# A change to a kernel

A Trainium2 kernel in raw Bass. Each change is traced through the code before it is run; then its result is given, and at the end why.

## The inputs

The reference program's inputs, by name, type and shape:

~~~text
x: float32 [32, 128, 128]
ctx_1024: float32 [32, 128, 128]
mask_BxS2_bf1: bool [32, 128]
mask_BxS_ik0: int32 [32, 128]
L0_xattn_Wq: float32 [128, 128]
L0_xattn_bq: float32 [128]
L0_xattn_Wk: float32 [128, 128]
L0_xattn_bk: float32 [128]
L0_xattn_Wv: float32 [128, 128]
L0_xattn_bv: float32 [128]
L0_xattn_Wo: float32 [128, 128]
L0_xattn_bo: float32 [128]
L0_ffn_w_gate: float32 [128, 8]
L0_ffn_w1: float32 [8, 128, 512]
L0_ffn_w2: float32 [8, 512, 128]
L1_xattn_Wq: float32 [128, 1024]
L1_xattn_Wkv: float32 [128, 2048]
L1_xattn_Wout: float32 [1024, 128]
L1_xattn_bout: float32 [128]
L1_ffn_w1: float32 [128, 512]
L1_ffn_b1: float32 [512]
L1_ffn_w2: float32 [512, 128]
L1_ffn_b2: float32 [128]
~~~

## The kernel

This version passes the check below. Parts that the changes do not touch are left out, as marked.

~~~python
import concourse.bass as bass
from concourse import mybir
from contextlib import ExitStack
FP32 = mybir.dt.float32
FP32R = mybir.dt.float32r
BF16 = mybir.dt.bfloat16
U8 = mybir.dt.uint8
U32 = mybir.dt.uint32
I32 = mybir.dt.int32
ALU = mybir.AluOpType
ACT = mybir.ActivationFunctionType
AXX = mybir.AxisListType.X
NB = 32
P = 128
NH = 16
G = 4
NU = NH // G
DH0 = P // NH
DH1 = 64
INNER = NH * DH1
PAIRS = INNER // P
NE = 8
HC = 4
# ... lines 24 to 33 left out
    for _ in range(3):
# ... lines 35 to 39 left out
def over_steps(engine, step, first, last, ahead, behind=2, between=None):
# ... lines 41 to 55 left out
def exists(m):
    return not isinstance(m, int) or 0 <= m < NB
def loads(m, p):
    return 8 * (m - p) + 16
def is_first(n):
    return isinstance(n, int) and n == -1
def wait(engine, semaphore, value):
    if isinstance(value, int) and value <= 0:
        return
    engine.wait_ge(semaphore, value)
def build(nc, x, ctx_in, mask_keys, mask_queries, wq0, bq0, wk0, bk0, wv0, bv0, wo0, bo0,
          gate_w, moe_w1, moe_w2, wq1, wkv1, wout1, bout1, ffn_w1, ffn_b1, ffn_w2, ffn_b2, out, c_dram, xs, ys):
    ctx = ExitStack()
    with ctx:
        def sb(name, shape, dt=FP32):
# ... lines 71 to 76 stand in the diff
        Y_BANK = (bank[4], bank[5], bank[6], bank[4])
        M_BANK, M2_BANK = bank[7], bank[5]
        O_BANK = bank[4][:, 3 * P:4 * P]
        ident = sb("ident", [P, P])
        ones3 = sb("ones3", [P, P], BF16)
# ... lines 82 to 87 left out
        upper = sb("upper", [P, P], BF16)
        onesb = sb("onesb", [P, P], BF16)
        zero = sb("zero", [P, P])
        X = sb("X", [P, NB, P])
        nat0 = sb("nat0", [P, 4, P])
        wqkT = sb("wqkT", [P, 2, P])
        wv0T = sb("wv0T", [P, P])
        wo0T = sb("wo0T", [P, P])
# ... lines 96 to 100 left out
        brow = sb("brow", [P, 4, P], BF16)
# ... lines 102 to 112 left out
        wv1 = sb("wv1", [P, INNER])
        wout = sb("wout", [P, PAIRS, P])
        gw = sb("gw", [P, NE])
# ... lines 116 to 118 left out
        f2 = sb("f2", [P, HC, P])
# ... lines 120 to 124 left out
        XN = sb("XN", [P, 2, P])
        CX = sb("CX", [P, 2, P])
        XCT = sb("XCT", [P, 2, 2, P])
        QF = sb("QF", [P, 2, NU, P])
        HF = sb("HF", [P, 2, NU, P])
        QS = sb("QS", [P, 2, NU, P], FP32R)
        QC, KC, PARTS = QF[:, 0, 0, :], QF[:, 1, 0, :], HF[:, 0, :, :]
# ... lines 132 to 140 stand in the diff
        rden = sb("rden", [P, 2, NH])
        PR = sb("PR", [P, NU, G * P])
        PTC = w1[:, 0:NU, :]
        PT0 = [YT[:, g // 2, PAIRS + 4 * (g % 2):PAIRS + 4 * (g % 2) + 4, :].rearrange("p j s -> p (j s)") for g in range(NU)]
        XND = sb("XND", [P, P])
        XDT = sb("XDT", [P, P])
        H = sb("H", [P, 2, HC, P])
# ... lines 148 to 151 left out
        chosen = sb("chosen", [P, NE], BF16)
# ... lines 153 to 169 left out
        XL, XT, YB = (PR[:, k, 0:TILE].rearrange("p (h s) -> p h s", h=2) for k in range(3))
        gidx = sb("gidx", [P, 2, 2], U32)
        GY = QF[:, 0, :, :].rearrange("p (a i) s -> p a i s", a=2)
        acc = QF[:, 1, 0:2, :]
        ld_bias, ld_mask, ld_w0, ld_w1, ld_ffn = (sem(s) for s in ("ld_bias", "ld_mask", "ld_w0", "ld_w1", "ld_ffn"))
        ld_bqk, ld_gate, ld_x0, ld_x1, ld_x2, ld_x3, ld_mk, ld_w2, ld_mq = (
            sem(s) for s in ("ld_bqk", "ld_gate", "ld_x0", "ld_x1", "ld_x2", "ld_x3", "ld_mk", "ld_w2", "ld_mq"))
        const_ready, pool_self, dve_self = (sem(s) for s in ("const_ready", "pool_self", "dve_self"))
# ... lines 178 to 184 stand in the diff
            counts = [(s, v if isinstance(v, int) else engine.to_reg(v)) for s, v in counts]
            engine.wait_ge(const_ready, 1)
            for s, v in counts:
                wait(engine, s, v)
# ... lines 189 to 196 stand in the diff
        mix = names("mix", "idx g0 g1 first done")
        d = names("d", "stat var veps rstd xn tr xct h hr y x")
# ... lines 199 to 219 left out
        def norm_alone_stats(dve, s, prev, m):
            wait_apart(dve, (prev, m + 1))
            nc.vector.bn_stats(stats[:, 2, :], X[:, bass.ds(m, 1), :].rearrange("p o d -> p (o d)")).then_inc(s["stat"], 1)
            wait_apart(dve, (s["stat"], m + 1), (s["rstd"], m))
            nc.vector.bn_aggr(mv[:, 2, :], stats[:, 2, :]).then_inc(s["var"], 1)
        def norm_alone_apply(dve, s, m):
            wait(dve, s["rstd"], m + 1)
            wait(dve, s["tr"], m)
            if s is rt:
                wait(dve, s["kept"], m)
            nc.vector.tensor_scalar(XND[:], X[:, bass.ds(m, 1), :].rearrange("p o d -> p (o d)"), mv[:, 2, 0:1],
                                    rstd[:, 2, :], ALU.subtract, ALU.mult).then_inc(s["xn"], 1)
# ... lines 232 to 238 left out
        def scale_pool(pool, s, m, p, g):
            wait(pool, s["rd"], NU * m + g + 1)
            unit = PR[:, g, :].rearrange("p (j k) -> p j k", j=G)
            nc.gpsimd.tensor_tensor(unit, unit, rden[:, p, G * g:G * g + G].unsqueeze(2).broadcast_to([P, G, P]),
                                    ALU.mult).then_inc(s["nm"], 1)
        def diagonal(p):
            first = VZ[:, p, 0:1, 0:DH0]
            return bass.AP(first.tensor, first.offset, [first.ap[0], [2 * DH1 + DH0, PAIRS], [DH1, 2], [1, DH0]])
# ... lines 247 to 256 stand in the diff
            for src, i in ((wq0, 0), (wk0, 1)):
                sp.dma_start(nat0[:, i, :], src).then_inc(ld_w0, 16)
            def early_loads(n):
                if n == -3:
                    for i, src in enumerate((bq0, bk0)):
                        sp.dma_start(bqk[:, i:i + 1], src.unsqueeze(1)).then_inc(ld_bqk, 16)
                    sp.dma_start(mk_bc[:, 0:4 * P], flat_mask[0:4 * P].partition_broadcast(P)).then_inc(ld_mask, 16)
# ... lines 264 to 269 stand in the diff
                if n == 0:
                    sp.dma_start(X[:, 8:14, :], x_v[:, 8:14, :]).then_inc(ld_x2, 16)
                if n == 1:
                    sp.dma_start(X[:, 14:20, :], x_v[:, 14:20, :]).then_inc(ld_x2, 16)
# ... lines 274 to 278 left out
            def late_loads(k):
                if k == 0:
                    sp.dma_start(X[:, 26:, :], x_v[:, 26:, :]).then_inc(ld_x3, 16)
                if k in (0, 2):
                    half = 4 * (k // 2)
                    sp.dma_start(w1[:, half:half + 4, :], moe_w1[half:half + 4].rearrange("e d h -> d e h")).then_inc(ld_ffn, 16)
                if k in (1, 3):
                    half = 4 * (k // 2)
# ... lines 287 to 292 left out
                if k == 2:
                    sp.dma_start(f1[:], ffn_w1).then_inc(ld_ffn, 16)
                    sp.dma_start(f2[:], ffn_w2.rearrange("(c p) d -> p c d", p=P)).then_inc(ld_ffn, 16)
                if k == 3:
# ... lines 297 to 304 stand in the diff
                    if isinstance(n, int) and m < 2:
                        sp.wait_ge(bd_zeroed, m + 1)
                    wait_apart(sp, (a["kw"], 16 * (m + 1)), (a["s"], NU * (m - 1)))
                    for j in range(G):
                        rows = spread(1 - p, 1).rearrange("(g j x) s -> j x g s", g=NU, j=G)[j]
                        sp.dma_start(KBD[32 * j:32 * j + 32, 1 - p, :, j, :].bitcast(FP32), rows).then_inc(a["bd"], 16)
# ... lines 311 to 317 left out
                if exists(n + 2):
                    m = n + 2
                    wait_apart(sp, (a["kl"], m + 1), (a["bd"], 16 * G * (m - 1)))
                    sp.dma_start(spread(p, 1).rearrange("(c o i) s -> c o i s", o=2, i=2),
                                 PARTS[:, 0:2, :].unsqueeze(1).broadcast_to([P, 2, 2, P])).then_inc(a["kw"], 16)
                    wait_apart(sp, (a["ql"], m + 1), (a["qs"], 16 * (m - 1)))
# ... lines 324 to 329 stand in the diff
                    for r in range(3):
                        sp.dma_start(brow[r:r + 1, :, :], brow_b[0:1, :, r, :]).then_inc(rows_moved, 16)
# ... lines 332 to 345 left out
            for e in range(NE):
                shift = sp.value_load(row_shift[0:1, e:e + 1], min_val=0, max_val=e * REGION)
                with sp.Fori(starts[e], starts[e + 1]) as t:
                    row = nc.s_assert_within(t * TILE + shift, e * REGION, e * REGION + NB * P)
                    wait_apart(sp, (b["tr"], t))
                    sp.dma_start(XL, xs[bass.ds(row, TILE), :].rearrange("(p h) d -> p h d", h=2)).then_inc(b["xl"], 16)
            total = starts[NE]
# ... lines 353 to 361 stand in the diff
                        sp.dma_start(c_rows[DH1 * half:DH1 * half + 3, 1 - p, :], c_dram[n + 1]).then_inc(c[f"mask{1 - p}"], 16)
                if exists(n - 2):
                    wait(sp, d["x"], n - 1)
                    sp.dma_start(out[n - 2], acc[:, p, :]).then_inc(out_stored[p], 16)
            over_steps(sp, step1, -2, NB + 1, 3)
            sp.wait_ge(out_stored[0], 8 * NB)
            sp.wait_ge(out_stored[1], 8 * NB)
        @block.gpsimd
        def _(pool):
# ... lines 371 to 451 left out
        def _(act):
# ... lines 453 to 455 left out
            def read_xct(s, m, p, both, free_sem, free_count):
                M_BANK = M2_BANK if s is a else bank[7]
                act.wait_ge(s["tr"], m + 1)
                wait(act, free_sem, free_count)
                k = 2 if both else 1
                nc.scalar.activation(XCT[:, p, 0:k, :], M_BANK[:, 0:k * P].rearrange("p (k s) -> p k s", k=k),
                                     ACT.Copy).then_inc(s["xct"], 1)
            def exponentials(s, m, p, g):
                wait_apart(act, (s["mx"], NU * m + g + 1), (s["t"], NU * (m - 1) + g + 1))
                for j in range(G):
                    h = G * g + j
                    last = nc.scalar.activation(PR[:, g, j * P:(j + 1) * P], S_BANK[g % 2][:, j * P:(j + 1) * P], ACT.Exp,
                                                bias=nmx[:, p, h:h + 1], accum_out=den[:, p, h:h + 1])
                last.then_inc(s["e"], 1)
            def read_PT(s, m, g):
# ... lines 471 to 506 stand in the diff
            act.wait_ge(rows_zeroed, 3)
            act.wait_ge(rt["counts"], 1)
# ... lines 509 to 512 left out
            with act.Fori(0, total) as t:
                for k in range(2):
                    act.wait_ge(b[f"h{k}"], t + 1)
                    act.wait_ge(b[f"y{k}"], t)
# ... lines 517 to 534 stand in the diff
                if exists(n - 1):
                    read_PT(c, n - 1, 3)
                if exists(n):
                    exponentials(c, n, p, 2)
                if exists(n - 1):
                    read_heads(0)
# ... lines 541 to 552 stand in the diff
            chain = [0]
            def link(ins):
# ... lines 555 to 606 left out
            def row_max(s, m, p, g):
                dve.wait_ge(s["s"], NU * m + g + 1)
                nc.vector.tensor_reduce(nmx[:, p, G * g:G * g + G], S_BANK[g % 2][:].rearrange("p (j k) -> p j k", j=G),
                                        AXX, ALU.max, negate=True).then_inc(s["mx"], 1)
# ... lines 611 to 613 left out
            def read_PT(s, m, g):
                dve.wait_ge(s["t"], NU * m + g + 1)
                wait(dve, s["pv"], NU * (m - 1) + g + 1)
                nc.vector.tensor_copy(PTC[:, g, :] if s is c else PT0[g], T_BANK[g % 2][:]).then_inc(s["pt0"], 1)
            def step0(n, p):
                q, l = 1 - p, n + 2
                if isinstance(n, int):
                    weights_and_masks(n)
                if exists(n):
                    row_max(a, n, p, 0)
# ... lines 624 to 631 stand in the diff
                    wait(dve, rt["place"], n - 3)
# ... lines 633 to 640 stand in the diff
                    bias_rows()
                if exists(l):
                    dve.wait_ge(a["kq"], l + 1)
                    nc.vector.scalar_tensor_tensor(KC, bank[4][:, 0:P], bqk[:, 1:2], mk_bc[:, bass.ds(l * P, P)],
                                                   ALU.add, ALU.mult).then_inc(a["kc"], 1)
                    wait(dve, a["qh"], l)
# ... lines 647 to 653 stand in the diff
                    nc.vector.tensor_copy(PARTS[:, 0, :].bitcast(FP32R), KC).then_inc(a["kh"], 1)
                    dve.wait_ge(a["kh"], l + 1)
                    nc.vector.tensor_tensor(PARTS[:, 1, :].bitcast(FP32R), KC, PARTS[:, 0, :], ALU.subtract).then_inc(a["kl"], 1)
# ... lines 657 to 664 stand in the diff
                if exists(n - 4):
                    wait(dve, rt["picked"], n - 3)
                    nc.vector.tensor_reduce(slot_f[:, :, bass.ds(n - 4, 1)].rearrange("p k o -> p (k o)"), picked[:], AXX,
                                            ALU.add).then_inc(rt["slots"], 1)
                if exists(n - 3):
                    wait_apart(dve, (rt["lgc"], n - 2))
                    nc.vector.max(top8[:], lgs[:]).then_inc(rt["top8"], 1)
# ... lines 672 to 706 stand in the diff
                    dve.wait_ge(a["o"], n)
                    xrow = X[:, bass.ds(n - 1, 1), :].rearrange("p o d -> p (o d)")
                    nc.vector.tensor_tensor(xrow, M2_BANK[:, 0:P], xrow, ALU.add).then_inc(a["x"], 1)
            over_steps(dve, step0, -3, NB + 3, 3, 4, late_inputs)
            dve.wait_ge(rt["slots"], NB)
            dve.wait_ge(rt["next"], NB)
# ... lines 713 to 754 left out
            def step1(n, p):
# ... lines 756 to 787 left out
                    nc.vector.tensor_copy(XDT[:], bank[7][:, 0:P]).then_inc(d["xct"], 1)
# ... lines 789 to 799 left out
                if exists(n - 2):
                    dve.wait_ge(d["h"], n - 1)
                    wait(dve, d["y"], n - 2)
                    for k in range(HC):
                        last = nc.vector.tensor_scalar(H[:, 0, k, :], bank[4][:, k * P:(k + 1) * P], fb1[:, k:k + 1], 0.0,
                                                       ALU.add, ALU.max)
                    last.then_inc(d["hr"], 1)
                if exists(n):
                    sums_reciprocal(c, n, p, 3)
# ... lines 809 to 826 stand in the diff
            mm = nc.tensor.matmul
            pe.wait_ge(const_ready, 1)
            pe.wait_ge(ld_w0, 32)
            for i in range(2):
                last = nc.tensor.transpose(bank[1][:, i * P:(i + 1) * P], nat0[:, i, :], ident[:])
            last.then_inc(set_pe, 1)
# ... lines 833 to 845 left out
            def transpose_in(s, m, p, both, m_free, m_count):
                M_BANK = M2_BANK if s is a else bank[7]
                pe.wait_ge(s["xn"], m + 1)
                if both:
                    pe.wait_ge(s[f"ctx{p}"], loads(m, p))
                wait(pe, m_free, m_count)
                last = nc.tensor.transpose(M_BANK[:, 0:P], XN[:, p, :], ident[:])
                if both:
                    last = nc.tensor.transpose(M_BANK[:, P:2 * P], CX[:, p, :], ident[:])
                last.then_inc(s["tr"], 1)
            def transpose_unit(s, m, g):
                wait(pe, s["e"] if s is a else s["nm"], NU * m + g + 1)
                wait(pe, s[f"pt{g % 2}"], 2 * m + g // 2)
                for j in range(G):
                    last = nc.tensor.transpose(T_BANK[g % 2][:, j * P:(j + 1) * P], PR[:, g, j * P:(j + 1) * P], ident[:])
                last.then_inc(s["t"], 1)
            def step0(n, p):
# ... lines 863 to 865 left out
                def scores(m, p, g):
                    waits = [(a["e"], NU * m + g - 1)]
                    if g == 0:
                        waits += [(a["qs"], 16 * (m + 1)), (a["bd"], 16 * G * (m + 1))]
                    wait_apart(pe, *waits)
                    mm(S_BANK[g % 2][:].rearrange("p (j k) -> p j k", j=G), ones3[:],
                       mk_rows[:, bass.ds(m * P, P)].unsqueeze(1).broadcast_to([P, G, P]), start=True, stop=False,
# ... lines 873 to 943 stand in the diff
                pe.wait_ge(b["xl"], t * 16 + 16)
                for k in range(2):
                    last = nc.tensor.transpose(bank[2][:, k * P:(k + 1) * P], XL[:, k, :], ident[:])
                last.then_inc(b["tr"], 1)
# ... lines 948 to 950 left out
            for e in range(NE):
                with pe.Fori(starts[e], starts[e + 1]) as t:
                    pe.wait_ge(b["xt"], t + 1)
                    for k in range(2):
                        pe.wait_ge(b[f"hr{k}"], t)
                        for i in range(HC):
                            last = mm(bank[k][:, i * P:(i + 1) * P], w1[:, e, i * P:(i + 1) * P], XT[:, k, :], start=True, stop=True)
                        last.then_inc(b[f"h{k}"], 1)
                    transpose_tile(t + 1)
                    for k in range(2):
                        pe.wait_ge(b[f"hr{k}"], t + 1)
                        pe.wait_ge(b[f"yc{k}"], t)
                        for i in range(HC):
                            last = mm(bank[4 + k][:, 0:P], H[:, k, i, :], w2[:, e, i, :], start=(i == 0), stop=(i == HC - 1))
                        last.then_inc(b[f"y{k}"], 1)
            total = starts[NE]
            pe.wait_ge(wq_scaled, 1)
# ... lines 968 to 988 stand in the diff
                                  XCT[:, q, 1 - g // 2, :], start=True, stop=True)
                    last.then_inc(c["y"], 1)
                def scores(m, p, pair):
                    wait(pe, c["yc"], NU * m + NU)
                    wait(pe, c["e"], NU * m + 2 * pair)
                    if pair == 0:
                        pe.wait_ge(c[f"mask{p}"], 2 * loads(m, p))
                    for j in range(G):
                        chunk = G * pair + j
                        for r in range(2):
                            half = slice(DH1 * r, DH1 * r + DH1)
                            mm(S_BANK[r][:, j * P:(j + 1) * P], QT1[half, p, chunk, :], KT1[half, p, chunk, :], start=(j == 0),
                               stop=False, skip_group_check=True)
                    for r in range(2):
                        half = slice(DH1 * r, DH1 * r + DH1)
                        mm(S_BANK[r][:], c_rows[half, p, :], ones_row[half, :], start=False, stop=True,
                           skip_group_check=True).then_inc(c["s"], 1)
                def values(m, p, pair):
# ... lines 1007 to 1017 stand in the diff
                            last = mm(bank[5 + pair][half, j * P:(j + 1) * P], V1[:, p, 2 * (G * pair + j) + r, :],
                                      PTC[:, 2 * pair + r, j * P:(j + 1) * P], start=True, stop=True)
                            if j == G - 1:
                                last.then_inc(c["pv"], 1)
                if exists(n):
                    scores(n, p, 0)
                if exists(m):
# ... lines 1025 to 1027 left out
                    transpose_in(c, m, q, True, *((c["xct"], m) if isinstance(n, int) and n < 1 else (c["x"], n - 1)))
                if exists(n - 1):
                    transpose_unit(c, n - 1, 2)
                    transpose_unit(c, n - 1, 3)
# ... lines 1032 to 1037 stand in the diff
                        pe.wait_ge(c["xct"], m + 1)
                    else:
                        wait(pe, c["x"], min(n - 1, NB))
# ... lines 1041 to 1080 stand in the diff
        "L1_xattn_Wq", "L1_xattn_Wkv", "L1_xattn_Wout", "L1_xattn_bout", "L1_ffn_w1", "L1_ffn_b1", "L1_ffn_w2", "L1_ffn_b2"]
def kernel(**inputs):
# ... lines 1083 to 1094 left out
        args.append(nc.dram_tensor(name, (rows, P), FP32, kind="Internal").ap())
# ... lines 1096 to 1098 left out
~~~

## The check

Each version is built for the chip and then run in the instruction-level simulator with its race detector on. The run must end, and the outputs must be finite and agree with the reference within bounds. A version can fail by a data race, a semaphore race, a deadlock, NaN or inf, wrong values, a read of memory that it has not written, or a refusal by the build. The simulator fills memory that was never written with NaN and refuses most reads of bytes that still belong to an earlier tile.

## Change 1, to the kernel above

~~~diff
--- before.py
+++ after.py
@@ -71,6 +71,7 @@
             return ctx.enter_context(nc.sbuf_tensor(name, shape, dt))
         def sem(name):
             return ctx.enter_context(nc.semaphore(name))
+        v_dram = nc.dram_tensor("second_layer_values", (NB, P, INNER), FP32, kind="Internal").ap()
         ctx.enter_context(nc.allow_non_contiguous_dma(reason="small bias and weight layouts"))
         bank = [ctx.enter_context(nc.psum_tensor(f"bank{i}", [P, 512], FP32)) for i in range(8)]
         S_BANK, T_BANK = bank[0:2], bank[2:4]
@@ -132,9 +133,11 @@
         KBD = sb("KBD", [P, 2, NU, G, P], FP32R)
         wide = sb("wide", [P, 2 * 2 * PAIRS, P])
         XK = wide[:, 0:2, :]
+        V_OUT = wide[:, PAIRS:2 * PAIRS, :].rearrange("p k s -> p (k s)")
         V1 = wide[:, 0:2 * PAIRS, :].rearrange("p (a k) s -> p a (k s)", a=2).rearrange("p a (h d) -> p a h d", h=NH)
         OT = wide[:, 2 * PAIRS:, :].rearrange("p (a k) s -> p a k s", a=2)
         OT0 = sb("OT0", [P, 2, P])
+        RTS = sb("RTS", [P, P])
         RB = sb("RB", [P, P])
         nmx = sb("nmx", [P, 2, NH])
         den = sb("den", [P, 2, NH])
@@ -178,7 +181,7 @@
         set_pe, set_copy, rows_moved, bd_zeroed = (sem(s) for s in ("set_pe", "set_copy", "rows_moved", "bd_zeroed"))
         rows_zeroed = sem("rows_zeroed")
         c_ready, c_stored = (sem(s) for s in ("c_ready", "c_stored"))
-        wq_scaled = sem("wq_scaled")
+        wq_scaled, ld_kv = sem("wq_scaled"), sem("ld_kv")
         wo_strips = sem("wo_strips")
         parts_ready, out_stored = sem("parts_ready"), [sem("out_stored0"), sem("out_stored1")]
         def wait_apart(engine, *counts):
@@ -189,8 +192,8 @@
         def names(prefix, words):
             return {w: sem(f"{prefix}_{w}") for w in words.split()}
         common = "stat var veps rstd xn ctx0 ctx1 tr xct "
-        a = names("a", common + "kq v0 qc qh ql kc kh kl kw qw vc qs bd s mx e rd rb t pt0 pt1 pv oT rt oN o x")
-        c = names("c", common + "mask0 mask1 v vc y yc s mx e rd nm t pt0 pt1 pv oT o x")
+        a = names("a", common + "kq v0 qc qh ql kc kh kl kw qw vc qs bd s mx e rd rb t pt0 pt1 pv rt rts oN o x pj pjv vst")
+        c = names("c", common + "mask0 mask1 v0 v1 y yc s mx e rd nm t pt0 pt1 pv oT o x")
         rt = names("rt", "stat var veps rstd xn kept tr xct lg lgc top8 topi tope hot chosen cnt place next picked slots "
                          "placed sc0 sc1 zeroed counts tiles final gap egap")
         b = names("b", "xl tr xt h0 h1 hr0 hr1 y0 y1 yc0 yc1 st")
@@ -247,10 +250,6 @@
         def spread(m_parity, operand):
             base = 2 * 4 * P * m_parity + 4 * P * operand
             return ys[base:base + 4 * P, :]
-        def slots(n, p):
-            q = 1 - p
-            return [((n, p, k), (n - 1, q, k + 2) if k < 2 else (n, p, k - 2), (n - 1, q, k + 1) if k < 3 else (n, p, 0))
-                    for k in range(NU)]
         @block.sync
         def _(sp):
             sp.dma_start(X[:, 0:2, :], x_v[:, 0:2, :]).then_inc(ld_x0, 16)
@@ -264,6 +263,7 @@
                     sp.dma_start(mk3[:], flat_mask.partition_broadcast(3)).then_inc(ld_mask, 16)
                     for src, i in ((wv0, 2), (wo0, 3)):
                         sp.dma_start(nat0[:, i, :], src).then_inc(ld_w2, 16)
+                    sp.dma_start(wv1[:], wkv1[:, INNER:]).then_inc(ld_kv, 16)
                     sp.dma_start(gw[:], gate_w).then_inc(ld_gate, 16)
                 if n == -1:
                     sp.dma_start(mk_bc[:, 4 * P:12 * P], flat_mask[4 * P:12 * P].partition_broadcast(P)).then_inc(ld_mk, 16)
@@ -297,8 +297,7 @@
                     for t, src in ((wqk1[:, 0, :], wq1), (wqk1[:, 1, :], wkv1[:, 0:INNER])):
                         sp.dma_start(t, src).then_inc(ld_w1, 16)
                 if k == 4:
-                    for t, src in ((wv1[:], wkv1[:, INNER:]), (wout[:], wout1.rearrange("(c p) d -> p c d", p=P))):
-                        sp.dma_start(t, src).then_inc(ld_w1, 16)
+                    sp.dma_start(wout[:], wout1.rearrange("(c p) d -> p c d", p=P)).then_inc(ld_w1, 16)
             def step0(n, p):
                 if exists(n + 1):
                     m = n + 1
@@ -324,6 +323,9 @@
                     for o in range(2):
                         sp.dma_start(spread(p, 0).rearrange("(c o i) s -> o c i s", o=2, i=2)[o],
                                      PARTS[:, 2 + o, :].unsqueeze(1).broadcast_to([P, 2, P])).then_inc(a["qw"], 16)
+                if exists(n + 1):
+                    wait_apart(sp, (a["pjv"], 2 * n + 4))
+                    sp.dma_start(v_dram[n + 1], V_OUT).then_inc(a["vst"], 16)
                 if isinstance(n, int) and n == -2:
                     sp.wait_ge(rows_zeroed, 1)
                     sp.wait_ge(parts_ready, 1)
@@ -353,9 +355,13 @@
             wait_apart(sp, (b["tr"], total))
             sp.dma_start(XL, xs[0:TILE, :].rearrange("(p h) d -> p h d", h=2)).then_inc(b["xl"], 16)
             wait_apart(sp, (b["xl"], total * 16 + 16))
+            sp.wait_ge(a["vst"], 16 * NB)
             def step1(n, p):
                 if exists(n + 2):
                     load_ctx(sp, c, n + 2, p)
+                if exists(n):
+                    wait(sp, c["pv"], NU * (n - 1))
+                    sp.dma_start(V1[:, p, :, :].rearrange("p h d -> p (h d)"), v_dram[n]).then_inc(c[f"v{p}"], 16)
                 if exists(n + 1):
                     wait(sp, c["s"], NU * n)
                     for half in range(2):
@@ -471,36 +477,44 @@
                 act.wait_ge(s["t"], NU * m + g + 1)
                 wait(act, s["pv"], NU * (m - 1) + g + 1)
                 nc.scalar.activation(PTC[:, g, :] if s is c else PT0[g], T_BANK[g % 2][:], ACT.Copy).then_inc(s["pt1"], 1)
+            def read_v_half(m, half):
+                act.wait_ge(a["pj"], 2 * m + half + 1)
+                if half == 0:
+                    wait_apart(act, (a["vst"], 16 * m))
+                nc.scalar.activation(V_OUT[:, 512 * half:512 * half + 512], bank[6][:], ACT.Copy).then_inc(a["pjv"], 1)
             def step0(n, p):
                 q, m, l = 1 - p, n + 1, n + 2
                 if exists(l):
                     read_xct(a, l, p, True, a["v0"], l - 1)
                 if exists(n):
                     exponentials(a, n, p, 0)
+                    exponentials(a, n, p, 1)
                 if exists(l):
                     act.wait_ge(a["qc"], l + 1)
                     wait(act, a["qw"], 32 * l)
                     nc.scalar.activation(PARTS[:, 2, :].bitcast(FP32R), QC, ACT.Copy).then_inc(a["qh"], 1)
+                if exists(m):
+                    read_v_half(m, 0)
                 if exists(n - 1):
                     read_PT(a, n - 1, 3)
                 if exists(n):
-                    exponentials(a, n, p, 1)
-                if exists(n):
                     exponentials(a, n, p, 2)
                 if exists(n - 1):
-                    act.wait_ge(a["pv"], NU * n)
-                    wait(act, a["o"], n - 2)
-                    nc.scalar.activation(OT0[:, q, :], O_BANK, ACT.Copy).then_inc(a["oT"], 1)
-                if exists(n):
+                    act.wait_ge(a["rt"], n)
+                    wait(act, a["oN"], n - 1)
+                    nc.scalar.activation(RTS[:], M2_BANK[:, 2 * P:3 * P], ACT.Copy).then_inc(a["rts"], 1)
+                if exists(m):
+                    read_v_half(m, 1)
+                if exists(n):
+                    exponentials(a, n, p, 3)
                     read_PT(a, n, 1)
-                    exponentials(a, n, p, 3)
                 if exists(m):
                     act.wait_ge(a["v0"], m + 1)
                     wait(act, a["pv"], NU * (m - 1))
                     nc.scalar.activation(diagonal(q), bank[4][:, 2 * P:3 * P].rearrange("p (k t d) -> p k t d", k=PAIRS, t=2),
                                          ACT.Copy).then_inc(a["vc"], 1)
             over_steps(act, step0, -3, NB, 3)
-            act.wait_ge(ld_w1, 64)
+            act.wait_ge(ld_w1, 48)
             nc.scalar.activation(wqk1[:, 0, :], wqk1[:, 0, :], ACT.Copy, scale=float(DH1) ** -0.5).then_inc(wq_scaled, 1)
             act.wait_ge(rt["gap"], 1)
             nc.scalar.activation(egap[:], gap[:], ACT.Exp).then_inc(rt["egap"], 1)
@@ -517,18 +531,13 @@
                     nc.scalar.activation(H[:, k, :, :].rearrange("p c s -> p (c s)"), bank[k][:], ACT.Relu).then_inc(b[f"hr{k}"], 1)
             def step1(n, p):
                 q, m = 1 - p, n + 1
-                def read_v(half):
-                    act.wait_ge(c["v"], 2 * m + half + 1)
-                    wait(act, c["pv"], NU * (m - 1))
-                    nc.scalar.activation(V1[:, q, 8 * half:8 * half + 8, :], bank[5 + half][:].rearrange("p (h d) -> p h d", h=8),
-                                         ACT.Copy).then_inc(c["vc"], 1)
                 def read_heads(half):
                     act.wait_ge(c["pv"], NU * (n - 1) + 2 * half + 2)
                     wait(act, c["o"], n - 2)
                     nc.scalar.activation(OT[:, q, 4 * half:4 * half + 4, :].rearrange("p c s -> p (c s)"), bank[5 + half][:],
                                          ACT.Copy).then_inc(c["oT"], 1)
                 if exists(m):
-                    read_xct(c, m, q, True, c["v"], 2 * (m - 1))
+                    read_xct(c, m, q, True, c["y"], NU * (m - 1))
                 if exists(n):
                     exponentials(c, n, p, 0)
                     exponentials(c, n, p, 1)
@@ -541,12 +550,7 @@
                     read_heads(1)
                 if exists(n):
                     exponentials(c, n, p, 3)
-                if exists(m):
-                    read_v(0)
-                if exists(n):
                     read_PT(c, n, 1)
-                if exists(m):
-                    read_v(1)
             over_steps(act, step1, -2, NB + 1, 3)
         @block.vector
         def _(dve):
@@ -624,8 +628,14 @@
                 if exists(n - 1):
                     dve.wait_ge(a["e"], NU * n)
                     nc.vector.reciprocal(rden[:, q, :], den[:, q, :]).then_inc(a["rd"], 1)
+                if exists(n - 2):
+                    norm_alone_stats(dve, rt, a["x"], n - 2)
                 if exists(n - 1):
                     read_PT(a, n - 1, 2)
+                if exists(n):
+                    row_max(a, n, p, 1)
+                if exists(n - 2):
+                    norm_alone_apply(dve, rt, n - 2)
                 if exists(n - 4):
                     dve.wait_ge(rt["cnt"], n - 3)
                     nc.vector.tensor_tensor(place[:], M_BANK[:, 0:NE], next_row[:], ALU.add).then_inc(rt["place"], 1)
@@ -633,8 +643,6 @@
                     nc.vector.tensor_tensor(next_row[:], M_BANK[:, NE:2 * NE], next_row[:], ALU.add).then_inc(rt["next"], 1)
                     nc.vector.tensor_tensor(picked[:], hot1[:], place[:].unsqueeze(1).broadcast_to([P, 2, NE]),
                                             ALU.mult).then_inc(rt["picked"], 1)
-                if exists(n - 2):
-                    norm_alone_stats(dve, rt, a["x"], n - 2)
                 if exists(n + 3):
                     norm_dve_stats(dve, a, None, n + 3, q)
                 if isinstance(n, int) and n == -2:
@@ -647,7 +655,7 @@
                     nc.vector.tensor_scalar(QC, bank[4][:, P:2 * P], float(DH0) ** -0.5, bqk[:, 0:1],
                                             ALU.mult, ALU.add).then_inc(a["qc"], 1)
                 if exists(n):
-                    row_max(a, n, p, 1)
+                    row_max(a, n, p, 2)
                 if exists(l):
                     dve.wait_ge(a["kc"], l + 1)
                     wait(dve, a["kw"], 16 * l)
@@ -657,8 +665,6 @@
                     dve.wait_ge(a["qh"], l + 1)
                     wait(dve, a["qw"], 32 * l)
                     nc.vector.tensor_tensor(PARTS[:, 3, :].bitcast(FP32R), QC, PARTS[:, 2, :], ALU.subtract).then_inc(a["ql"], 1)
-                if exists(n):
-                    row_max(a, n, p, 2)
                 if exists(n - 3):
                     dve.wait_ge(rt["lg"], n - 2)
                     nc.vector.tensor_copy(lgs[:], M_BANK[:, 0:NE]).then_inc(rt["lgc"], 1)
@@ -672,35 +678,33 @@
                 if exists(n - 4):
                     wait_apart(dve, (rt["slots"], n - 3), (rt[f"sc{p}"], 2 * loads(n - 6, p) if exists(n - 6) else 0))
                     nc.vector.tensor_copy(scat_idx[:, p, :].unsqueeze(2), slot_f[:, :, bass.ds(n - 4, 1)]).then_inc(rt["placed"], 1)
+                if exists(n):
+                    row_max(a, n, p, 3)
                 if exists(n - 3):
                     wait_apart(dve, (rt["top8"], n - 2))
                     nc.vector.max_index(topi[:], top8[:], lgs[:]).then_inc(rt["topi"], 1)
                     nc.vector.tensor_copy(topv[:, :, bass.ds(n - 3, 1)], top8[:, 0:2].unsqueeze(2))
-                if exists(n - 2):
-                    norm_alone_apply(dve, rt, n - 2)
+                if exists(n):
+                    read_PT(a, n, 0)
                 if exists(n - 3):
                     wait_apart(dve, (rt["topi"], n - 2))
                     nc.vector.tensor_copy(tope[:, :, bass.ds(n - 3, 1)], topi[:, 0:2].unsqueeze(2)).then_inc(rt["tope"], 1)
-                if exists(n - 3):
                     wait(dve, rt["tope"], n - 2)
                     nc.vector.tensor_tensor(hot1[:], iota_e[:].unsqueeze(1).broadcast_to([P, 2, NE]),
                                             tope[:, :, bass.ds(n - 3, 1)].broadcast_to([P, 2, NE]), ALU.is_equal).then_inc(rt["hot"], 1)
-                if exists(n):
-                    read_PT(a, n, 0)
+                if exists(n - 2):
+                    dve.wait_ge(rt["tr"], n - 1)
+                    wait(dve, rt["lg"], n - 2)
+                    nc.vector.tensor_copy(XDT[:], M_BANK[:, 0:P]).then_inc(rt["xct"], 1)
                 if exists(n - 3):
                     wait(dve, rt["hot"], n - 2)
                     wait(dve, rt["cnt"], n - 3)
                     nc.vector.tensor_tensor(chosen[:], hot1[:, 0, :], hot1[:, 1, :], ALU.add).then_inc(rt["chosen"], 1)
-                if exists(n - 2):
-                    dve.wait_ge(rt["tr"], n - 1)
-                    wait(dve, rt["lg"], n - 2)
-                    nc.vector.tensor_copy(XDT[:], M_BANK[:, 0:P]).then_inc(rt["xct"], 1)
-                if exists(n):
-                    row_max(a, n, p, 3)
-                if exists(n - 1):
-                    dve.wait_ge(a["oT"], n)
-                    wait(dve, a["rt"], n)
-                    nc.vector.tensor_tensor(OT0[:, q, :], OT0[:, q, :], M2_BANK[:, 2 * P:3 * P], ALU.mult).then_inc(a["oN"], 1)
+                if exists(n - 1):
+                    dve.wait_ge(a["pv"], NU * n)
+                    dve.wait_ge(a["rts"], n)
+                    wait(dve, a["o"], n - 2)
+                    nc.vector.tensor_tensor(OT0[:, q, :], O_BANK, RTS[:], ALU.mult).then_inc(a["oN"], 1)
                 if exists(n + 3):
                     norm_dve_apply(dve, a, n + 3, q)
                 if exists(n - 1):
@@ -809,18 +813,18 @@
                 if exists(n + 2):
                     wait_apart(dve, (mix["done"], n + 3))
                     norm_dve_stats(dve, c, None, n + 2, p)
-                if exists(n - 2):
-                    dve.wait_ge(d["y"], n - 1)
-                    wait(dve, out_stored[p], loads(n - 4, p))
-                    nc.vector.tensor_tensor(acc[:, p, :], bank[7][:, 0:P],
-                                            X[:, bass.ds(n - 2, 1), :].rearrange("p o d -> p (o d)"),
-                                            ALU.add).then_inc(d["x"], 1)
                 if exists(n + 2):
                     norm_dve_apply(dve, c, n + 2, p)
                 if exists(n - 1):
                     dve.wait_ge(c["o"], n)
                     xrow = X[:, bass.ds(n - 1, 1), :].rearrange("p o d -> p (o d)")
                     nc.vector.tensor_tensor(xrow, bank[7][:, 0:P], xrow, ALU.add).then_inc(c["x"], 1)
+                if exists(n - 2):
+                    dve.wait_ge(d["y"], n - 1)
+                    wait(dve, out_stored[p], loads(n - 4, p))
+                    nc.vector.tensor_tensor(acc[:, p, :], bank[4][:, 0:P],
+                                            X[:, bass.ds(n - 2, 1), :].rearrange("p o d -> p (o d)"),
+                                            ALU.add).then_inc(d["x"], 1)
             over_steps(dve, step1, -2, NB + 1, 3)
         @block.tensor
         def _(pe):
@@ -873,71 +877,90 @@
                        skip_group_check=True)
                     mm(S_BANK[g % 2][:], QS[:, p, g, :], KBD[:, p, g, :, :].rearrange("p j s -> p (j s)"),
                        start=False, stop=True, skip_group_check=True).then_inc(a["s"], 1)
-                def values(m, p, g):
-                    if g == 0:
-                        wait(pe, a["pt0"], 2 * m + 2)
-                        wait(pe, a["pt1"], 2 * m + 2)
-                        pe.wait_ge(a["vc"], m + 1)
-                        wait(pe, a["oT"], m)
-                        if exists(l):
-                            pe.wait_ge(a["qc"], l + 1)
-                    for j in range(G):
-                        h = G * g + j
+                def values(m, p):
+                    wait(pe, a["pt0"], 2 * m + 2)
+                    wait(pe, a["pt1"], 2 * m + 2)
+                    wait(pe, a["vc"], min(m + 2, NB) if isinstance(n, int) else m + 2)
+                    if exists(l):
+                        pe.wait_ge(a["qc"], l + 1)
+                    for h in range(NH):
+                        g, j = h // G, h % G
                         last = mm(O_BANK[DH1 * (j % 2):DH1 * (j % 2) + DH1, :], VZ[:, p, h, :], PT0[g][:, j * P:(j + 1) * P],
                                   start=(h < 2), stop=(h >= NH - 2))
-                    last.then_inc(a["pv"], 1)
+                        if j == G - 1:
+                            last.then_inc(a["pv"], 1)
                 def project():
                     pe.wait_ge(a["xct"], l + 1)
                     wait(pe, a["vc"], n + 1)
                     mm(bank[4][:, 0:P], wqkT[:, 1, :], XCT[:, p, 1, :], start=True, stop=True)
                     mm(bank[4][:, P:2 * P], wqkT[:, 0, :], XCT[:, p, 0, :], start=True, stop=True).then_inc(a["kq"], 1)
-                for k, (scored, turned, _) in enumerate(slots(n, p)):
-                    if exists(scored[0]):
-                        scores(*scored)
-                    if k == 1 and exists(n - 3):
-                        wait(pe, rt["xct"], n - 2)
-                        if exists(n - 4):
-                            wait(pe, rt["next"], n - 3)
-                        mm(M_BANK[:, 0:NE], XDT[:], gw[:], start=True, stop=True).then_inc(rt["lg"], 1)
-                    if exists(turned[0]):
-                        transpose_unit(a, turned[0], turned[2])
-                    if k == 0 and exists(n - 4):
-                        pe.wait_ge(rt["xct"], min(n - 2, NB) if isinstance(n, int) else n - 2)
-                        wait(pe, rt["lgc"], n - 3)
-                        wait(pe, rt["chosen"], n - 3)
-                        mm(M_BANK[:, 0:NE], upper[:], chosen[:], start=True, stop=True)
-                        mm(M_BANK[:, NE:2 * NE], onesb[:], chosen[:], start=True, stop=True).then_inc(rt["cnt"], 1)
-                    if k == 0 and exists(l):
-                        transpose_in(a, l, p, True, *((a["xct"], l) if isinstance(n, int) and n < 2 else (a["x"], n - 1)))
-                    if k == 2 and exists(n - 2):
-                        wait(pe, rt["xn"], n - 1)
-                        if exists(n - 3):
-                            wait(pe, rt["lgc"], n - 2)
-                        nc.tensor.transpose(M_BANK[:, 0:P], XND[:], ident[:]).then_inc(rt["tr"], 1)
-                    if k == 2 and exists(n - 1):
-                        wait(pe, a["rb"], n)
-                        wait(pe, a["oN"], n - 1)
-                        nc.tensor.transpose(M2_BANK[:, 2 * P:3 * P], RB[:], ident[:]).then_inc(a["rt"], 1)
-                        for g in range(NU):
-                            values(n - 1, q, g)
-                    if k == 3 and exists(m):
-                        if isinstance(n, int) and n == -1:
-                            pe.wait_ge(set_copy, 2)
-                            pe.wait_ge(rows_moved, 48)
-                        pe.wait_ge(a["qc"], min(l + 1, NB) if isinstance(n, int) else l + 1)
-                        wait(pe, a["oT"], min(n, NB) if isinstance(n, int) else n)
-                        mm(bank[4][:, 2 * P:3 * P], XCT[:, q, 1, :], wv0T[:], start=True, stop=False)
-                        mm(bank[4][:, 2 * P:3 * P], ones3[:], brow[:, 0, :], start=False, stop=True).then_inc(a["v0"], 1)
-                    if k == 0 and exists(l):
-                        project()
-                    if k == 3 and exists(n - 1):
-                        wait(pe, a["oN"], n)
-                        if exists(l):
-                            pe.wait_ge(a["xct"], l + 1)
-                        else:
-                            wait(pe, a["x"], n - 1)
-                        mm(M2_BANK[:, 0:P], OT0[:, q, :], wo0T[:], start=True, stop=False)
-                        mm(M2_BANK[:, 0:P], ones3[:], brow[:, 1, :], start=False, stop=True).then_inc(a["o"], 1)
+                def second_layer_v(f):
+                    if isinstance(n, int) and n == -1:
+                        pe.wait_ge(ld_kv, 16)
+                    wait(pe, a["pjv"], 2 * m + f)
+                    mm(bank[6][:], XCT[:, q, 1, :], wv1[:, 512 * f:512 * f + 512], start=True, stop=True).then_inc(a["pj"], 1)
+                if exists(n):
+                    scores(n, p, 0)
+                if exists(n - 1):
+                    transpose_unit(a, n - 1, 2)
+                if exists(n - 4):
+                    wait(pe, rt["xct"], min(n - 2, NB) if isinstance(n, int) else n - 2)
+                    wait(pe, rt["lgc"], n - 3)
+                    wait(pe, rt["chosen"], n - 3)
+                    mm(M_BANK[:, 0:NE], upper[:], chosen[:], start=True, stop=True)
+                    mm(M_BANK[:, NE:2 * NE], onesb[:], chosen[:], start=True, stop=True).then_inc(rt["cnt"], 1)
+                if exists(l):
+                    transpose_in(a, l, p, True, *((a["xct"], l) if isinstance(n, int) and n < 2 else (a["x"], n - 1)))
+                if exists(n):
+                    scores(n, p, 1)
+                if exists(m):
+                    second_layer_v(0)
+                if exists(l):
+                    project()
+                if exists(n - 1):
+                    transpose_unit(a, n - 1, 3)
+                if exists(n - 3):
+                    wait(pe, rt["xct"], n - 2)
+                    if exists(n - 4):
+                        wait(pe, rt["next"], n - 3)
+                    mm(M_BANK[:, 0:NE], XDT[:], gw[:], start=True, stop=True).then_inc(rt["lg"], 1)
+                if exists(n):
+                    scores(n, p, 2)
+                if exists(m):
+                    second_layer_v(1)
+                if exists(n):
+                    transpose_unit(a, n, 0)
+                if exists(n - 2):
+                    wait(pe, rt["xn"], n - 1)
+                    if exists(n - 3):
+                        wait(pe, rt["lgc"], n - 2)
+                    nc.tensor.transpose(M_BANK[:, 0:P], XND[:], ident[:]).then_inc(rt["tr"], 1)
+                if exists(n - 1):
+                    wait(pe, a["rb"], n)
+                    wait(pe, a["rts"], n - 1)
+                    if exists(l):
+                        pe.wait_ge(a["xct"], l + 1)
+                    else:
+                        wait(pe, a["x"], n - 1)
+                    nc.tensor.transpose(M2_BANK[:, 2 * P:3 * P], RB[:], ident[:]).then_inc(a["rt"], 1)
+                if exists(n):
+                    scores(n, p, 3)
+                if exists(n - 1):
+                    values(n - 1, q)
+                if exists(n):
+                    transpose_unit(a, n, 1)
+                if exists(m):
+                    if isinstance(n, int) and n == -1:
+                        pe.wait_ge(set_copy, 2)
+                        pe.wait_ge(rows_moved, 48)
+                    pe.wait_ge(a["qc"], min(l + 1, NB) if isinstance(n, int) else l + 1)
+                    wait(pe, a["oN"], n)
+                    mm(bank[4][:, 2 * P:3 * P], XCT[:, q, 1, :], wv0T[:], start=True, stop=False)
+                    mm(bank[4][:, 2 * P:3 * P], ones3[:], brow[:, 0, :], start=False, stop=True).then_inc(a["v0"], 1)
+                if exists(n - 1):
+                    wait(pe, a["oN"], n)
+                    mm(M2_BANK[:, 0:P], OT0[:, q, :], wo0T[:], start=True, stop=False)
+                    mm(M2_BANK[:, 0:P], ones3[:], brow[:, 1, :], start=False, stop=True).then_inc(a["o"], 1)
             over_steps(pe, step0, -3, NB + 3, 3, 4)
             pe.wait_ge(ld_ffn, 112)
             def transpose_tile(t):
@@ -968,21 +991,14 @@
             pe.wait_ge(rows_zeroed, 5)
             def step1(n, p):
                 q, m = 1 - p, n + 1
-                def project_v(half):
-                    if exists(n - 1):
-                        wait(pe, c["oT"], 2 * (n - 1) + half + 1)
-                    else:
-                        pe.wait_ge(c["yc"], NU * m + half + 2)
-                    mm(bank[5 + half][:], XCT[:, q, 1, :], wv1[:, 512 * half:512 * half + 512], start=True, stop=True).then_inc(c["v"], 1)
                 def project_y(g):
                     if g == 0:
                         pe.wait_ge(c["xct"], m + 1)
-                        if exists(n - 3):
-                            pe.wait_ge(d["hr"], n - 2)
+                        wait(pe, d["x"], n - 2)
                     elif g == 3:
                         pe.wait_ge(c["yc"], NU * m + 1)
                     else:
-                        wait(pe, c["vc"], 2 * m - 2 + g)
+                        wait(pe, c["oT"], 2 * m - 4 + g)
                     for j in range(G):
                         chunk = G * (g % 2) + j
                         last = mm(Y_BANK[g][:, j * P:(j + 1) * P], wqk1[:, 1 - g // 2, chunk * P:(chunk + 1) * P],
@@ -1007,11 +1023,10 @@
                     if pair == 0:
                         wait(pe, c["pt0"], 2 * m + 2)
                         wait(pe, c["pt1"], 2 * m + 2)
+                        pe.wait_ge(c[f"v{p}"], loads(m, p))
+                        wait(pe, c["oT"], 2 * m)
                         if exists(n + 1):
                             pe.wait_ge(c["yc"], NU * (n + 1) + 3)
-                        else:
-                            pe.wait_ge(c["vc"], 2 * NB)
-                            wait(pe, c["oT"], 2 * m)
                     for j in range(G):
                         for r in range(2):
                             half = slice(DH1 * r, DH1 * r + DH1)
@@ -1032,6 +1047,8 @@
                 if exists(m):
                     for g in range(NU):
                         project_y(g)
+                if exists(n):
+                    scores(n, p, 1)
                 if exists(n - 2):
                     wait(pe, d["xn"], n - 1)
                     if exists(m):
@@ -1041,40 +1058,34 @@
                     nc.tensor.transpose(bank[7][:, 0:P], XND[:], ident[:]).then_inc(d["tr"], 1)
                 if exists(n):
                     transpose_unit(c, n, 0)
-                    scores(n, p, 1)
                 if exists(n - 1):
                     for pair in range(2):
                         values(n - 1, q, pair)
                 if exists(n - 2):
                     wait(pe, d["xct"], n - 1)
+                    wait(pe, d["x"], n - 2)
                     if exists(m):
                         pe.wait_ge(c["yc"], NU * m + 4)
-                    else:
-                        wait(pe, d["hr"], n - 2)
                     for kk in range(HC):
                         last = mm(bank[4][:, kk * P:(kk + 1) * P], f1[:, kk * P:(kk + 1) * P], XDT[:], start=True, stop=True)
                     last.then_inc(d["h"], 1)
-                if exists(m):
-                    project_v(0)
                 if exists(n):
                     transpose_unit(c, n, 1)
-                if exists(n - 2):
-                    wait(pe, d["hr"], n - 1)
-                    wait(pe, d["xct"], n - 1)
-                    for kk in range(HC):
-                        mm(bank[7][:, 0:P], H[:, 0, kk, :], f2[:, kk, :], start=(kk == 0), stop=False)
-                    mm(bank[7][:, 0:P], ones3[:], brow[:, 3, :], start=False, stop=True).then_inc(d["y"], 1)
-                if exists(m):
-                    project_v(1)
-                if exists(n - 1):
-                    wait(pe, c["oT"], 2 * n)
+                if exists(n - 1):
                     if exists(n - 2):
-                        wait(pe, d["x"], n - 1)
+                        wait(pe, d["xct"], n - 1)
                     elif exists(m):
                         pe.wait_ge(c["xct"], m + 1)
                     for kk in range(PAIRS):
+                        if kk % 4 == 0:
+                            wait(pe, c["oT"], 2 * (n - 1) + kk // 4 + 1)
                         mm(bank[7][:, 0:P], OT[:, q, kk, :], wout[:, kk, :], start=(kk == 0), stop=False)
                     mm(bank[7][:, 0:P], ones3[:], brow[:, 2, :], start=False, stop=True).then_inc(c["o"], 1)
+                if exists(n - 2):
+                    wait(pe, d["hr"], n - 1)
+                    for kk in range(HC):
+                        mm(bank[4][:, 0:P], H[:, 0, kk, :], f2[:, kk, :], start=(kk == 0), stop=False)
+                    mm(bank[4][:, 0:P], ones3[:], brow[:, 3, :], start=False, stop=True).then_inc(d["y"], 1)
             over_steps(pe, step1, -2, NB + 1, 3)
 _INS = ["x", "ctx_1024", "mask_BxS2_bf1", "mask_BxS_ik0", "L0_xattn_Wq", "L0_xattn_bq", "L0_xattn_Wk", "L0_xattn_bk",
         "L0_xattn_Wv", "L0_xattn_bv", "L0_xattn_Wo", "L0_xattn_bo", "L0_ffn_w_gate", "L0_ffn_w1", "L0_ffn_w2",
~~~

### Trace

1. The hunks, in order.
 - `v_dram` is added, Internal DRAM of (32, 128, 1024) FP32.
 - `V_OUT = wide[:, 8:16]` flat, and `RTS` [128, 128] FP32, 512 bytes per partition.
 - Semaphores: `ld_kv`; a loses `oT` and gains `rts pj pjv vst`; c swaps `v vc` for `v0 v1`.
 - `slots` is removed.
 - SP: wv1 is loaded early on `ld_kv`; wout is alone at k == 4; a store to `v_dram` per step0; a reload into V1 per step1; a wait on `vst` between the layers.
 - ACT step0: `read_v_half` from bank 6, RTS from bank 5, exponentials reordered. `ld_w1` wait becomes 48. ACT step1: `read_v` is removed, and `read_xct` is freed by `c["y"]`.
 - DVE step0: reordered; OT0 now comes from O_BANK times RTS. DVE step1: acc reads bank 4.
 - PE step0: written out in line, with `second_layer_v` into bank 6. PE step1: `project_v` is removed, waits in `project_y` and `values` change, d's y moves to bank 4, and o comes before it.

2. Names and space. The printed semaphores add up to 39 (a) + 27 (c) + 29 (rt) + 12 + 5 + 11 + 30 = 153, under the 256 on the core, of which some are reserved. SBUF growth is 512 bytes. V_OUT (slots 8 to 15) does not touch OT (16 onward) or XK (0 and 1).

3. wv1 and `ld_w1`. Does PE read wv1 before it lands? `pe.wait_ge(ld_kv, 16)` at n = -1 precedes the first `second_layer_v`. The `ld_w1` DMAs printed are two for wqk1 and one for wout, 48, which matches the ACT wait. Closed for the printed lines.

4. Bank 6 and V_OUT in layer 0. PE waits `pjv >= 2m + f` before each write. For m = 0, f = 0 that is 0; f = 1 waits 1; m = 1, f = 0 waits 2. Each is the ACT read of the preceding content. ACT half 0 waits `vst >= 16m`, so V_OUT is stored before it is rewritten. SP at step n waits `pjv >= 2n + 4 = 2m + 2`, both halves. XCT[:, q, 1] is ready because the previous step's `project` waited `xct`; its overwrite waits `v0 >= l - 1`, and that v0 follows both second-layer matmuls on PE, whose matmuls complete in program order. Closed.

5. Bank 5 in layer 0. PE writes RT after `xct >= l + 1` or `x >= n - 1`; ACT reads it after `rt >= n`; o is written after `oN >= n`, which follows `rts >= n`. RTS is rewritten after `oN >= n - 1`. The bank is handed over by semaphores each time. Its operands are legal too: the DVE product has one PSUM input (O_BANK) and one SBUF input (RTS).

6. Bank 4 in layer 0. `values` waits `vc` and `qc`; DVE reads O_BANK after `pv >= NU * n`; v0 waits `oN >= n`; ACT reads v0 and signals `vc`; the next `project` waits `vc >= n + 1`. The Trainium skill (PSUM page) says two engines must not touch one bank and quadrant at the same time, and here they are chained. Closed.

7. Is there a cycle in step0 for a middle n? ACT needs row_max 0 and 1, then `qc`, then pj half 0. PE gives scores 0 and 1, second_layer_v(0) and project before asking for `pjv >= 2m + 1`. DVE's row_max 2 needs scores 2, which needs only `e >= 4n + 1` and earlier PE work. `lg` needs `next >= n - 3`, issued earlier in DVE's step. Row_max 3 needs scores 3, behind tr (needs `lgc`, earlier on DVE) and rt (needs `rb`). No cycle among the printed lines. The pool engine's order for rstd, kept and rb is left out, so its part stays unjudged.

8. V1 reload. SP waits `c["pv"] >= NU * (n - 1)`, which is blocks up to n - 2 finished, the last readers of V1[:, p]. `values` waits `c[f"v{p}"] >= loads(m, p)`: block 0 gives 16, block 1 gives 8 * (1 - 1) + 16 = 16, block 2 gives 32. SP's `a["vst"] >= 16 * NB` puts all stores first. Closed.

9. Layer 1, `project_y`. The new wait for g = 1 and 2 is `wait(pe, c["oT"], 2 * m - 4 + g)` with m = n + 1, so 2n - 1 and 2n. What does `c["oT"]` count? Only `read_heads(half)` increments it. At step n it waits `c["pv"] >= NU * (n - 1) + 2 * half + 2`, so it reads block n - 1, and its increment brings the count to 2(n - 1) + half + 1. PE's own out-projection agrees: it waits `2 * (n - 1) + kk // 4 + 1` for block n - 1. So the value 2n - 1 means half 0 of block n - 1 has been read.

10. Where does PE issue the values of block n - 1? In the same step n, in `for pair in range(2): values(n - 1, q, pair)`, after `for g in range(NU): project_y(g)`. Before step n's values, blocks 0 to n - 2 give at most 2(n - 1) = 2n - 2, one less than 2n - 1. First trips:
 - n = -1, m = 0: waits -3 and -2, skipped by `wait`.
 - n = 0, m = 1: waits -1 and 0, skipped.
 - n = 1, m = 2: g = 1 waits `oT >= 1`. No values has been issued yet, since at step 0 block n - 1 = -1 does not exist. oT is 0.

11. Can anything else release that wait? At step 1 ACT's `read_heads(0)` waits `c["pv"] >= 2`. `c["pv"]` is incremented only in PE's step1 `values`, behind the blocked wait on PE's own stream. `values` itself also waits `c["yc"] >= NU * (n + 1) + 3` = 11 at n = 1, so it needs y of block 2 up to g = 2. The two are tied in a circle: y(2, g = 1) waits for oT, oT for pv, pv for values(0), and values(0) stands behind y(2). Does the old line show the same lag? It waited on `vc` at 2m - 2 + g, block m - 1, which the previous step filled by `read_v`; the oT lag is longer by a block, because values run one step behind scores. The new number reaches one block too far.

12. Remaining places in layer 1. Bank 4 between d and y: y(0) waits `d["x"] >= n - 2`, block n - 3, issued in DVE's previous step, so this one is reachable. f1's write waits `yc >= NU * m + 4`. The second feed-forward matmul waits `hr >= n - 1` before reusing bank 4. `read_xct` is freed by `c["y"] >= NU * (m - 1)`, all of block m - 2, the same XCT parity. Bank 7's o waits `d["xct"] >= n - 1`. These close.

13. Weighing. Layer 0's new handoffs hold in the printed lines, with pool's order unseen. The wait in `project_y` at n = 1 asks for `c["oT"] >= 1` while it is 0, and its only producer depends on later PE instructions. That holds on every schedule. The forecast is that layer 0 and the expert stage run, then PE stops in the second layer at step n = 1 before y of block 2, g = 1, with ACT, DVE and SP coming to rest behind it: a deadlock.

Verdict before the run: it deadlocks (chance of passing: 3 in 100).

### Result

The version deadlocked.

~~~text
DeadlockException: Deadlock detected!
simulate(): machine quiescent with 41 timeline(s) still parked — deadlock:
  core 0 I-1728: parked on SemWait { wait: SyncWait { sync_type: semaphore, id: 187, ant_name: Some("c_rd"), wait_mode: sem_ge_imm, wait_value: Some(6), wait_reg: None }, receive_overhead_ns: 35 }
  core 0 I-2577: parked on SemWait { wait: SyncWait { sync_type: semaphore, id: 185, ant_name: Some("c_mx"), wait_mode: sem_ge_imm, wait_value: Some(7), wait_reg: None }, receive_overhead_ns: 4 }
  core 0 I-4966: parked on SemWait { wait: SyncWait { sync_type: semaphore, id: 182, ant_name: Some("c_y"), wait_mode: sem_ge_imm, wait_value: Some(10), wait_reg: None }, receive_overhead_ns: 11 }
  core 0 I-7154: parked on SemWait { wait: SyncWait { sync_type: semaphore, id: 193, ant_name: Some("c_oT"), wait_mode: sem_ge_imm, wait_value: Some(1), wait_reg: None }, receive_overhead_ns: 29 }
[cut]
~~~

## Trying a fix

Steps 9 to 11 found this. `c_oT >= 1` is the wait of `project_y` at n = 1, g = 1; `c_y >= 10` is block 2's same product missing; `c_mx >= 7` and `c_rd >= 6` trail in block 1. The listing is cut. A repair can name block n - 2.

~~~diff
--- before.py
+++ after.py
@@ -999,5 +999,5 @@
                         pe.wait_ge(c["yc"], NU * m + 1)
                     else:
-                        wait(pe, c["oT"], 2 * m - 4 + g)
+                        wait(pe, c["oT"], 2 * m - 6 + g)
                     for j in range(G):
                         chunk = G * (g % 2) + j
~~~

At step n the last values in banks 5 and 6 belong to block n - 2, and 2 * m - 6 + g equals 2 * (n - 2) + g, exactly its half's `oT` count, reached in ACT's previous step. At n = 2 it asks 1 and 2; earlier steps skip it, and `scores` already waited for the older `yc` reads. Steady steps and the tail run for the first time, so a hidden race or a cycle through left-out DVE or pool lines remains possible, though the printed handoffs close. Chance of passing: 84 in 100.

The patched version passed the check.

The pass bears out the new count: with one line changed, the run ends with no race reported and outputs within bounds; the patched version was not run on a chip. It cures the fault. PE still waits until ACT has read the bank's last heads, so no order needed is lost and none is added, and the change keeps all its parts. The printed lines show no second place with this slip.

## Why change 1 failed

The rule comes from the code: a wait must not need an increment that depends on later instructions of the same engine's stream. Before the change the wait on `c["vc"]` was safe: ACT's `read_v` had emptied banks 5 and 6 of `project_v` in the previous step, and `project_v` itself had waited for the heads there. A chip would hang too, because the semaphore can never reach 1 (not run).

The trace in hindsight. Step 9 recounted `c["oT"]`, step 10 set it against the place of `values`, and step 11 closed the circle; its 11 for `c["yc"]` at n = 1 recounts correctly. One remark in step 11 is false: it calls the `oT` lag longer than the `vc` lag by a block. The old wait named block m - 1 = n, while the last heads read before step n's values are those of block n - 2, so the lag is two blocks longer, as the repair's 2m - 6 against the old 2m - 2 shows. Step 11's conclusion, one block too far, is right. Step 7 left Pool's part of layer 0 open because its lines are left out; the run reached the second layer's waits, so no layer 0 deadlock stopped it, and the patched version, which differs in one line, ran to its end.

To carry over. When a bank-reuse wait is moved to another semaphore, work out which block the new count names and check that its producer does not depend on work the waiting engine issues later; test the first trip where the wait is above zero.
